# A change to a kernel

A Trainium2 kernel in raw Bass. Each change is traced through the code before it is run; then its result is given, and at the end why.

## The inputs

From the reference program:

~~~python
kernel_name = 'mk_gnn_ffn_d1_gnn_r8_6ed4af'
~~~

The reference program's inputs, by name, type and shape:

~~~text
x: float32 [6250, 256]
src: int32 [206250]
dst: int32 [206250]
L0_gnn_W: float32 [256, 256]
L0_gnn_a_src: float32 [8, 32]
L0_gnn_a_dst: float32 [8, 32]
L0_gnn_gamma: float32 [256]
L0_gnn_beta: float32 [256]
L0_ffn_gate_w: float32 [256, 16]
L0_ffn_gate_b: float32 [16]
L0_ffn_w1: float32 [16, 256, 512]
L0_ffn_b1: float32 [16, 512]
L0_ffn_w2: float32 [16, 512, 256]
L0_ffn_b2: float32 [16, 256]
L0_ffn_gamma: float32 [256]
L0_ffn_beta: float32 [256]
~~~

## The kernel

This version passes the check below. Parts that the changes do not touch are left out, as marked.

~~~python
from contextlib import ExitStack
import concourse.bass as bass
import numpy as np
from concourse import mybir
F32 = mybir.dt.float32
BF16 = mybir.dt.bfloat16
I32 = mybir.dt.int32
I16 = mybir.dt.int16
U32 = mybir.dt.uint32
ALU = mybir.AluOpType
ACT = mybir.ActivationFunctionType
AX = mybir.AxisListType
P = 128
N, D = 6250, 256
# ... lines 15 to 22 left out
YROW = D + 2
GRP = 7
NGRP = TILES // GRP
# ... lines 26 to 47 left out
SEGS = 2 * TILES + 1
# ... lines 49 to 51 left out
EXPERTS, FF = 16, 512
KD, KF = D // P, FF // P
# ... lines 54 to 57 left out
FFN_BODY = 4
FFN_LAG = 3
FFN_AHEAD = 3
FFN_SPARE = FFN_LAG + FFN_BODY + FFN_AHEAD
DROWS = PADFFN + FFN_SPARE * P
FFN_LIST = 128
LIST_AT = 4 * EXPERTS
DUMP = 2 * TILES * P
FFN_TILES = MAXFFN + FFN_LAG + FFN_BODY
MINFFN = 2 * N // P
WLOADS = ((0, 2), (2, 4), (4, 8), (8, 12), (12, 16))
# ... lines 69 to 86 left out
def build(nc, x, src, dst, W, a_src, a_dst, gamma, beta, gate_w, gate_b, w1, b1, w2, b2, fgamma, fbeta, out, stage=9):
    ctx = ExitStack()
    with ctx:
# ... lines 90 to 99 left out
        y_rows = nc.dram_tensor("y_rows", [(TILES + 1) * P, YROW], F32).ap()
# ... lines 101 to 103 left out
        ident = sb("ident", [P, P])
        zeroed = sem("zeroed")
        norms = Norms(sem)
        w_in = [sem(f"w_in{q}") for q in range(len(WLOADS))]
# ... lines 108 to 114 left out
        nmr = nsb("nmr", [P, TILES])
# ... lines 116 to 119 left out
        finish = Finish(nc, nodes, turn_taken, x_all, ident, rstd, nmr, gates, gw, gb, y_rows, listing)
        with ExitStack() as graph:
            acc = graph.enter_context(nc.sbuf_tensor("acc", [P, TILES, SUM], F32))
            finish.acc = acc
            with ExitStack() as first_tile, ExitStack() as edge:
# ... lines 125 to 133 left out
                with ExitStack() as lists:
# ... lines 135 to 144 left out
                    turn = lsb("turn", [P, SEGS + 1])
                    stage1(nc, x, src, dst, W, a_src, a_dst, table, src_pad, dst_pad, dst_half, x_all, acc, ident,
                           node_iota, node_id, neg_first, mean_var, rstd, nmr, norms, raw_sc, lo_f, lo_i,
                           chunk_range, unsorted, y_rows, listing, zeroed, finish, step_no, ones, turn)
                    opening = Opening(nc, first_tile, src_pad, dst_pad, dst_half, table, ident, lo_i, neg_main)
                    stage2(nc, opening, node_id, step_no, ones, turn, ident, table, schedule, zeroed, raw_sc, dst_tab, lo_f, chunk_range, unsorted, neg_first,
                           neg_main, counts, seg_max, finish, gamma, beta, gate_w, gate_b)
                    with nc.cleanup_on_exit():
                        bounds(nc, opening, table, schedule, src_pad, dst_pad, ident, node_iota, neg_first, dst_tab, dst_split,
                               counts, seg_max)
                        overflow(nc, opening, table, schedule, src_pad, dst_pad, acc, ident, node_iota, neg_first, dst_tab, counts)
                stage3(nc, opening, table, src_pad, dst_pad, dst_half, finish, node_iota, node_id, neg_main, dst_split, lo_i)
        w1_sb = right("w1_sb", [P, EXPERTS, KD, FF])
        w2_sb = right("w2_sb", [P, EXPERTS, KF, D])
        b1T = right("b1T", [P, EXPERTS, KF])
        put_all, get_all = right("put_all", [P, FFN_LIST], dt=I32), right("get_all", [P, FFN_LIST], dt=I32)
        expert_l, passes_i = right("expert_l", [1, FFN_LIST + 4], dt=I32), right("passes_i", [P, 2], dt=I32)
        second = right("second", [P, FFN_LIST])
        get_at, xt = right("get_at", [P, FFN_BODY], dt=I32), right("xt", [P, FFN_BODY, YROW])
        x_in = [sem(f"x5_in{i}") for i in range(FFN_BODY)]
        last_tiles(nc, finish, finish.base, listing, y_rows, w1, w2, b1, w1_sb, w2_sb, b1T, w_in, put_all, get_all,
                   expert_l, passes_i, second, get_at, xt, x_in, right, listers)
# ... lines 167 to 170 left out
        stage6(nc, b1T, b2, w1, w2, w1_sb, w2_sb, w_in, y_rows, chosen, ident, put_all, get_all, second, expert_l, passes_i, get_at, xt, x_in,
# ... lines 172 to 174 left out
def stage1(nc, x, src, dst, W, a_src, a_dst, table, src_pad, dst_pad, dst_half, x_all, acc, ident, node_iota, node_id,
           neg_first, mean_var, rstd, nmr, norms, raw_sc, lo_f, lo_i, chunk_range, unsorted, y_rows,
           listing, zeroed, finish, step_no, ones_2, turn):
    with ExitStack() as ctx:
# ... lines 179 to 215 left out
        xn = sb("xn", [P, GRP, D])
        xnT = sb("xnT", [P, GRP, D])
        rows = sb("rows", [P, GRP, D])
        ps_t = [pb(f"ps_t{i}", [P, 512]) for i in range(2)]
        ps_h = [pb(f"ps_h{i}", [P, 512]) for i in range(4)]
        x_in = [sem(f"x_in{i}") for i in range(NGRP)]
        w_in = sem("w_in")
# ... lines 223 to 251 left out
        def _(sp):
            def x_rows(g):
                t0 = g * GRP
                nt = GRP if g < NGRP - 1 else GRP - 1
                sp.dma_start(x_all[:, t0:t0 + nt, :],
                             x[t0 * P:(t0 + nt) * P, :].rearrange("(t p) d -> p t d", p=P)).then_inc(x_in[g], 16)
# ... lines 258 to 275 left out
            for g in range(2, NGRP):
                x_rows(g)
            sp.dma_start(x_all[0:LAST, FULL, :], x[FULL * P:N, :]).then_inc(x_in[NGRP - 1], 16)
            for it in range(1):
                for k in range(GRP):
                    sp.wait_ge(rows_ready, k + 1)
                    sp.dma_start(table[k * P:(k + 1) * P, 0:D], rows[:, k, :]).then_inc(rows_out[k], 16)
            with sp.Fori(1, NGRP) as it:
                for k in range(GRP):
                    sp.wait_ge(rows_ready, it * GRP + (k + 1))
                    sp.dma_start(table[bass.ds(it * (GRP * P) + k * P, P), 0:D], rows[:, k, :]).then_inc(rows_out[k], 16)
            sp.wait_ge(acc_zero, 1)
            sp.dma_start(y_rows[TILES * P:(TILES + 1) * P, :], acc[:, 0, 0:YROW]).then_inc(zeroed, 16)
            sp.dma_start(listing.rearrange("(p c) -> p c", p=P),
                         acc[:, :, :].rearrange("p t s -> p (t s)")[:, 0:DROWS // P]).then_inc(zeroed, 16)
            for k in range(GRP):
                sp.wait_ge(rows_out[k], 16 * NGRP)
            sp.wait_ge(edges_out, 48)
        @block.gpsimd
        def _(pool):
            pool.memset(ident[:, :], 0.0).then_inc(consts, 1)
            pool.memset(a_blk[:, :, :], 0.0).then_inc(consts, 1)
            pool.wait_ge(consts, 2)
            pool.affine_select(out=ident[:, :], in_=ident[:, :], compare_op=ALU.not_equal, fill=1.0, base=0,
# ... lines 300 to 317 left out
            pool.memset(turn[:, :], 1.0).then_inc(consts, 1)
            pool.wait_ge(consts, 13)
            pool.memset(turn[:, 0:1], 0.0).then_inc(consts, 1)
            pool.memset(turn[:, TILES:TILES + 1], -float(FULL)).then_inc(consts, 1)
            pool.memset(turn[:, TILES + 1:TILES + 2], 0.0).then_inc(consts, 1)
            pool.memset(turn[:, SEGS:SEGS + 1], 0.0).then_inc(consts, 1)
# ... lines 324 to 335 left out
        def _(act):
            act.dma_start(w_ext[:, :, 0:D], W.rearrange("(a p) n -> p a n", p=P)).then_inc(w_in, 16)
            act.dma_start(a_col[:, 0, :], a_src.rearrange("(a h) d -> (h d) a", a=2)).then_inc(w_in, 16)
            act.dma_start(a_col[:, 1, :], a_dst.rearrange("(a h) d -> (h d) a", a=2)).then_inc(w_in, 16)
            def root(g):
                act.wait_ge(norms.var_ready, g + 1)
                act.activation(rstd[:, g * GRP:(g + 1) * GRP], nmr[:, g * GRP:(g + 1) * GRP], ACT.Sqrt).then_inc(norms.std_ready, 1)
            def norm(g, k):
# ... lines 344 to 348 left out
                act.activation(xn[:, k, :], x_all[:, t, :], ACT.Identity,
                               bias=nmr[:, t:t + 1], scale=rstd[:, t:t + 1]).then_inc(xn_ready, 1)
            def turned(g, k):
# ... lines 352 to 355 left out
                act.activation(xnT[:, k, :], ps_t[t % 2][:, 0:D], ACT.Copy).then_inc(xnT_ready, 1)
            act.preload_act_table(ACT.Sqrt)
            for a in range(2):
                act.wait_ge(w_tr, a + 1)
                act.activation(w_T[:, a, :], ps_t[a][:, 0:D], ACT.Copy).then_inc(w_tr_copied, 1)
# ... lines 361 to 365 left out
            for g in range(NGRP):
                for k in range(GRP):
                    if k < GRP - 1:
                        norm(g, k + 1)
                    elif g < NGRP - 1:
                        norm(g + 1, 0)
                    turned(g, k)
                    if k == 2 and g < NGRP - 1:
# ... lines 374 to 376 left out
        def _(dve):
# ... lines 378 to 382 left out
            def feature_stats(g):
                dve.wait_ge(x_in[g], 16 if g < NGRP - 1 else 32)
                group_stats(dve, link, lambda k: x_all[:, g * GRP + k, :], stats, mv, spare, mean_var, g)
                dve.tensor_scalar(nmr[:, g * GRP:(g + 1) * GRP], mean_var[:, g * GRP:(g + 1) * GRP, 1], EPS, None,
                                  ALU.add).then_inc(norms.var_ready, 1)
            def feature_scale(g):
# ... lines 389 to 391 left out
                dve.scalar_tensor_tensor(nmr[:, at], mean_var[:, at, 0], -1.0, rstd[:, at], ALU.mult,
                                         ALU.mult).then_inc(norms.scale_ready, 1)
            def score_columns():
                dve.wait_ge(w_in, 48)
# ... lines 396 to 439 left out
            def first_edges():
# ... lines 441 to 446 left out
                for c in range(2):
                    dve.tensor_scalar(part_diag[0:TILES, c, :], ident[0:TILES, 0:TILES], parts[0:TILES, c:c + 1], None,
# ... lines 449 to 456 left out
            def projected(g, ks):
                for k in ks:
# ... lines 459 to 462 left out
                    dve.tensor_copy(rows[:, k, :], ps_h[k % 4][:, 0:D]).then_inc(rows_ready, 1)
# ... lines 464 to 502 left out
        def _(pe):
            pe.wait_ge(consts, 3)
            pe.wait_ge(w_in, 48)
            for j in range(2):
                for k in range(2):
                    last = pe.transpose(ps_t[j][:, k * P:(k + 1) * P], w_ext[:, k, j * P:(j + 1) * P], ident[:, :])
# ... lines 509 to 517 left out
            def turn(g, k):
                t = g * GRP + k
                pe.wait_ge(xn_ready, t + 1)
                if t >= 2:
                    pe.wait_ge(xnT_ready, t - 1)
                for a in range(2):
                    last = pe.transpose(ps_t[t % 2][:, a * P:(a + 1) * P], xn[:, k, a * P:(a + 1) * P], ident[:, :])
                last.then_inc(xn_tr, 1)
# ... lines 526 to 550 left out
            turn(0, 0)
            for g in range(NGRP):
                for k in range(GRP):
                    if k < GRP - 1:
                        turn(g, k + 1)
                    elif g < NGRP - 1:
                        turn(g + 1, 0)
# ... lines 558 to 561 left out
def stage2(nc, opening, node_id, step_no, ones, turn, ident, table, schedule, zeroed, raw_sc, dst_tab, lo_f, chunk_range, unsorted, neg_first, neg_main, counts,
           seg_max, finish, gamma, beta, gate_w, gate_b):
    with ExitStack() as ctx:
# ... lines 565 to 569 left out
        S = SEGS
        B = SEGS + 1
# ... lines 572 to 612 left out
        def _(act):
            opening.cast(act)
            opening.sources(act, ps_edges)
            act.wait_ge(main_ready, 1)
            opening.relative(act, ps_edges)
            opening.rows(act)
        @block.tensor
        def _(pe):
            pe.wait_ge(best_ready, 1)
            pe.transpose(ps_best[0:2 * HEADS, 0:P], best[:, :, :].rearrange("p a h -> p (a h)"), ident[:, :]).then_inc(best_turned, 1)
# ... lines 623 to 626 left out
        def _(dve):
# ... lines 628 to 633 left out
            dve.tensor_scalar(best_diag[:, :], ident[0:2 * HEADS, 0:2 * HEADS], best_col[:, 0:1], None, ALU.mult).then_inc(best_ready, 1)
# ... lines 635 to 665 left out
            link(dve.tensor_scalar(steps_i[:, :], steps_i[:, :], P.bit_length() - 1, None, ALU.arith_shift_right))
# ... lines 667 to 684 left out
            dve.tensor_scalar(counts[:, 0:1], counts[:, 0:1], QUAD.bit_length() - 1, None, ALU.arith_shift_right).then_inc(counts_ready, 1)
            dve.tensor_scalar(counts[:, 2:3], counts[:, 2:3], QUAD.bit_length() - 1, None, ALU.arith_shift_right).then_inc(counts_ready, 1)
            dve.tensor_scalar(counts[:, 1:2], counts[:, 1:2], 10, None, ALU.arith_shift_right).then_inc(counts_ready, 1)
# ... lines 688 to 691 left out
            def steps(v):
                return v.unsqueeze(2).to_broadcast([P, K, B])
            with dve.Fori(0, blocks) as b:
                link.loop(b, 0, 10)
                link(dve.tensor_tensor(ge[:, :, :], steps(step_no[:, :]), segments(first[:, :]), ALU.is_ge))
# ... lines 697 to 700 left out
                link(dve.tensor_tensor(at[:, :, :], ge[:, :, :], segments(turn[:, :]), ALU.mult))
# ... lines 702 to 723 left out
class Opening:
    def __init__(self, nc, ctx, src_pad, dst_pad, dst_half, table, ident, lo_i, neg_main):
# ... lines 726 to 729 left out
        self.src_pad, self.dst_pad, self.table, self.ident = src_pad, dst_pad, table, ident
# ... lines 731 to 747 left out
    def rows(self, act):
        act.wait_ge(self.row_in, 16)
        act.activation(self.hotT[:, :], self.dst_row[:, :], ACT.Abs, bias=self.neg_id[:, 0:1]).then_inc(self.apart_ready, 1)
        act.wait_ge(self.apart_ready, 1)
        act.activation(self.hotT[:, :], self.hotT[:, :], ACT.Relu, bias=1.0, scale=-1.0).then_inc(self.hotT_ready, 1)
# ... lines 753 to 755 left out
    def edges_up(self, pe, bank):
        pe.wait_ge(self.cast_ready, 1)
        pe.transpose(bank[:, D:D + 2 * WCH], self.edges_f[:, :], self.ident[0:2 * WCH, 0:2 * WCH]).then_inc(self.turned_up, 1)
    def sources(self, act, bank):
        act.wait_ge(self.turned_up, 1)
        for g in range(NG):
            act.activation(self.idx[g][:, :], bank[:, D + GSTART[g]:D + GSTART[g] + GROUPS[g]], ACT.Copy).then_inc(self.idx_ready, 1)
    def relative(self, act, bank):
        act.activation(self.rel[:, :], bank[:, D + WCH:D + 2 * WCH], ACT.Identity,
                       bias=self.neg_main[:, 0:1]).then_inc(self.rel_ready, 1)
    def gathers(self, pool, g):
        pool.wait_ge(self.idx_ready, g + 1)
        for k in range(GROUPS[g]):
            pool.indirect_dma_start(self.gat[:, GSTART[g] + k, :], None, self.table,
                                    bass.IndirectOffsetOnAxis(ap=self.idx[g][:, k:k + 1], axis=0)).then_inc(self.landed[g], 16)
class Steps:
    def __init__(self, nc, ctx, name, schedule, src_pad, dst_pad):
# ... lines 773 to 780 left out
        self.done, self.sp_turn = sem("step_done"), sem("sp_turn")
# ... lines 782 to 785 left out
    def fetch(self, sp, q):
        sp.dma_start(self.row[:, :], self.schedule[bass.ds(q >> ((ROWSTEPS // QUAD).bit_length() - 1), 1), :]).then_inc(self.row_in, 16)
        sp.wait_ge(self.row_in, q * 16 + 16)
        sp.sem_inc(self.sp_turn, 1)
        for k in range(QUAD):
            pos = sp.value_load(self.row[0:1, bass.ds(self.place(q, k), 1)], min_val=0, max_val=E)
            for to, of in ((self.src_i, self.src_pad), (self.dst_i, self.dst_pad)):
                sp.dma_start(to[:, k:k + 1], of[bass.ds(pos, P)].rearrange("(p e) -> p e", e=1)).then_inc(self.edges_in, 16)
        sp.wait_ge(self.done, q * QUAD + QUAD)
        sp.sem_inc(self.sp_turn, 1)
def bounds(nc, opening, table, schedule, src_pad, dst_pad, ident, node_iota, neg_first, dst_tab, dst_split, counts, seg_max):
    with ExitStack() as ctx:
# ... lines 798 to 830 left out
        def _(sp):
            steps = step_count(sp)
            with sp.If(steps > 0):
                with sp.Fori(0, steps) as it:
                    each.fetch(sp, it)
                sp.sem_inc(each.sp_turn, 1)
        @block.gpsimd
        def _(pool):
            opening.gathers(pool, 1)
            steps = step_count(pool)
            with pool.If(steps > 0):
                with pool.Fori(0, steps) as it:
                    pool.wait_ge(each.edges_in, it * (32 * QUAD) + 32 * QUAD)
                    pool.sem_inc(pool_turn, 1)
                    for k in range(QUAD):
                        pool.indirect_dma_start(gat[:, k, :], None, table,
                                                bass.IndirectOffsetOnAxis(ap=each.src_i[:, k:k + 1], axis=0)).then_inc(landed[k], 16)
        @block.tensor
        def _(pe):
            steps = step_count(pe)
            with pe.If(steps > 0):
                pe.wait_ge(ones_ready, 1)
                with pe.Fori(0, steps) as it:
                    for k in range(QUAD):
                        n = it * QUAD + k + 1
                        pe.wait_ge(hot_ready, n)
                        pe.transpose(ps_hot[:, 0:P], hot[:, :], ident[:, :]).then_inc(hot_tr, 1)
# ... lines 858 to 864 left out
        def _(dve):
            link = Chain(dve, dve_chain)
            dve.memset(ones[:, :], 1.0).then_inc(ones_ready, 1)
            steps = step_count(dve)
            with dve.If(steps > 0):
                def heads(v):
                    return v.unsqueeze(1).to_broadcast([P, HEADS // 2, P])
                def step(it, k):
# ... lines 873 to 881 left out
                    dve.tensor_tensor(diag[:, :, :], ident[:, :].unsqueeze(1).to_broadcast([P, HEADS, P]),
# ... lines 883 to 893 left out
                with dve.Fori(0, steps) as it:
# ... lines 895 to 910 left out
def overflow(nc, opening, table, schedule, src_pad, dst_pad, acc, ident, node_iota, neg_first, dst_tab, counts):
    with ExitStack() as ctx:
# ... lines 913 to 945 left out
        def _(sp):
            with sp.Fori(0, step_count(sp)) as it:
                each.fetch(sp, it)
        @block.gpsimd
        def _(pool):
            opening.gathers(pool, 2)
            with pool.Fori(0, step_count(pool)) as it:
                pool.wait_ge(each.edges_in, it * (32 * QUAD) + 32 * QUAD)
                pool.sem_inc(pool_turn, 1)
                for k in range(QUAD):
                    pool.indirect_dma_start(gat[:, k, :], None, table,
                                            bass.IndirectOffsetOnAxis(ap=each.src_i[:, k:k + 1], axis=0)).then_inc(landed[k], 16)
# ... lines 958 to 966 left out
        def _(pe):
            def step(it, k):
# ... lines 969 to 971 left out
                pe.transpose(ps_hot[:, 0:P], hot[:, :], ident[:, :]).then_inc(hot_tr, 1)
# ... lines 973 to 1008 left out
def stage3(nc, opening, table, src_pad, dst_pad, dst_half, finish, node_iota, node_id, neg_main, dst_split, lo_i):
    with ExitStack() as ctx:
# ... lines 1011 to 1024 left out
        ps_t = pb("ps_t_f", [P, 512])
# ... lines 1026 to 1035 left out
        pool_turn = sp_turn = finish.turn_taken
# ... lines 1037 to 1046 left out
        def over_tiles(eng, body, link=None):
# ... lines 1048 to 1057 left out
        def _(sp):
            def window(t):
                return sp.value_load(lo_i[0:1, bass.ds(t, 1)], min_val=0, max_val=E)
            def edges(t):
                lo = window(t)
                sp.wait_ge(cast_ready, t)
                sp.sem_inc(sp_turn, 1)
# ... lines 1065 to 1067 left out
            def tile(t, head, old, last=False):
                if not head:
                    lo = window(t)
                    sp.wait_ge(hotT_ready, t)
                    sp.sem_inc(sp_turn, 1)
# ... lines 1073 to 1075 left out
                if old >= 3:
                    finish.record(sp, t - 3, sp_turn)
            over_tiles(sp, tile)
        @block.gpsimd
        def _(pool):
            def tile(t, head, old, last=False):
# ... lines 1082 to 1084 left out
                for g in range(NG):
# ... lines 1086 to 1089 left out
                    for k in range(groups[g]):
# ... lines 1091 to 1093 left out
                        pool.indirect_dma_start(gat[:, GSTART[g] + k, :], None, table,
                                                bass.IndirectOffsetOnAxis(ap=idx[g][:, k:k + 1], axis=0)).then_inc(landed[g], 16)
            over_tiles(pool, tile)
        @block.scalar
        def _(act):
            act.preload_act_table(ACT.Exp)
            def rows(t):
                act.wait_ge(row_in, t * 16 + 16)
                act.wait_ge(look_done, t * NG)
                act.activation(hotT[:, :], dst_row[:, :], ACT.Abs, bias=neg_id[:, bass.ds(t, 1)]).then_inc(apart_ready, 1)
                act.wait_ge(apart_ready, t + 1)
                act.activation(hotT[:, :], hotT[:, :], ACT.Relu, bias=1.0, scale=-1.0).then_inc(hotT_ready, 1)
# ... lines 1106 to 1109 left out
            def sources(t, g):
                act.wait_ge(turned_up, t + 1)
                act.wait_ge(landed[g], t * (16 * GROUPS[g]))
                act.activation(idx[g][:, :], ps_t[:, D + GSTART[g]:D + GSTART[g] + GROUPS[g]], ACT.Copy).then_inc(idx_ready, 1)
            def relative(t):
                act.wait_ge(hot_ready, t * NG)
                act.activation(rel[:, :], ps_t[:, D + WCH:D + 2 * WCH], ACT.Identity,
                               bias=neg_main[:, bass.ds(t, 1)]).then_inc(rel_ready, 1)
            def tile(t, head, old, last=False):
# ... lines 1119 to 1125 left out
                for g in range(NG):
# ... lines 1127 to 1130 left out
                    if g == 1 and old >= 2:
                        finish.norm_outer(act, t - 2)
                        finish.turned(act, t - 2, ps_t)
# ... lines 1134 to 1138 left out
                    if g == NG - 1 and not last:
                        rows(t + 1)
# ... lines 1141 to 1145 left out
                    if not last:
                        sources(t + 1, g)
# ... lines 1148 to 1153 left out
        def _(pe):
            by_chunk = hotT[:, :].rearrange("n (j p) -> n j p", p=P)
            def edges_up(t):
                pe.wait_ge(cast_ready, t + 1)
                pe.wait_ge(rel_ready, t)
                pe.transpose(ps_t[:, D:D + 2 * WCH], edges_f[:, :],
                             finish.ident[0:2 * WCH, 0:2 * WCH]).then_inc(turned_up, 1)
# ... lines 1161 to 1183 left out
            def tile(t, head, old, last=False):
                if not last:
                    edges_up(t + 1)
                for g in range(NG):
# ... lines 1188 to 1194 left out
                    if g == 0 and old >= 2:
                        finish.turn(pe, t - 2, ps_t)
# ... lines 1197 to 1261 left out
        last = dve.bn_stats(stats[:, k, :], source(k))
# ... lines 1263 to 1265 left out
        last = dve.bn_aggr(mv[:, k, :], stats[:, k, :])
# ... lines 1267 to 1272 left out
class Finish:
    def __init__(self, nc, ctx, turn_taken, x_all, ident, rstd, nmr, gates, gw, gb, y_rows, lists):
# ... lines 1275 to 1278 left out
        self.x_all, self.acc, self.ident, self.rstd, self.nmr = x_all, None, ident, rstd, nmr
        self.gates, self.gw, self.gb, self.y_rows, self.lists = gates, gw, gb, y_rows, lists
        self.gam_sb, self.bet_sb = sb("gam", [P, D]), sb("bet", [P, D])
        self.xn, self.num, self.z, self.low = sb("xn_f", [P, D]), sb("num", [P, SUM]), sb("z", [P, D]), sb("low", [P, D])
# ... lines 1283 to 1290 left out
        self.ones_sq, self.before = sb("ones_sq", [P, P], BF16), sb("before", [P, P], BF16)
# ... lines 1292 to 1314 left out
        self.sent, self.listed = sem("sent"), sem("listed")
# ... lines 1316 to 1348 left out
    def x(self, a):
        return one(self.x_all[:, bass.ds(a, 1), :])
# ... lines 1351 to 1353 left out
    def average(self, dve, link, a):
# ... lines 1355 to 1361 left out
        link(dve.tensor_tensor(num, num, self.xn[:, :], ALU.add))
# ... lines 1363 to 1386 left out
    def scale_outer(self, dve, link, a):
        dve.wait_ge(self.std2_ready, a + 1)
        link(dve.reciprocal(self.rstd[:, bass.ds(a, 1)], self.std2[:, :]))
        dve.scalar_tensor_tensor(self.nmr[:, bass.ds(a, 1)], self.mv2[:, 0:1], -1.0, self.rstd[:, bass.ds(a, 1)],
                                 ALU.mult, ALU.mult).then_inc(self.scale2_ready, 1)
    def choose(self, dve, link, a, ps_route, c=0):
# ... lines 1393 to 1405 left out
    def place(self, dve, link, a, ps_route, iota):
# ... lines 1407 to 1419 left out
        if not (isinstance(a, int) and a == 0):
# ... lines 1421 to 1447 left out
    def scatter(self, pool, a, n):
        m = LAST if a == FULL else P
        pool.wait_ge(self.spots_ready, n + 1)
        for c in range(2):
            pool.indirect_dma_start(self.lists.rearrange("(r e) -> r e", e=1),
                                    bass.IndirectOffsetOnAxis(ap=self.at_i[0:m, n, c:c + 1], axis=0),
# ... lines 1454 to 1457 left out
    def norm_inner(self, act, a):
        if not (isinstance(a, int) and a == 0):
            act.wait_ge(self.var1_ready, a)
        act.activation(self.xn[:, :], self.x(a), ACT.Identity, bias=self.nmr[:, bass.ds(a, 1)],
                       scale=self.rstd[:, bass.ds(a, 1)]).then_inc(self.xn_ready, 1)
    def root_inner(self, act, a):
        act.wait_ge(self.var1_ready, a + 1)
        act.activation(self.std1[:, :], self.var1[:, :], ACT.Sqrt).then_inc(self.std1_ready, 1)
    def root_outer(self, act, a):
        act.wait_ge(self.var2_ready, a + 1)
        act.activation(self.std2[:, :], self.var2[:, :], ACT.Sqrt).then_inc(self.std2_ready, 1)
    def centre(self, act, a):
        act.wait_ge(self.scale1_ready, a + 1)
        act.activation(self.z[:, :], self.num[:, 0:D], ACT.Identity, bias=self.nmr1[:, :],
                       scale=self.rstd1[:, :]).then_inc(self.z_ready, 1)
# ... lines 1473 to 1483 stand in the diff
        act.activation(self.yT[:, :], ps_t[:, 0:D], ACT.Copy).then_inc(self.yT_ready, 1)
# ... lines 1485 to 1494 stand in the diff
        if shared and not (isinstance(a, int) and a == 0):
            pe.wait_ge(self.list_ready, a)
        for d in range(KD):
            pe.matmul(ps_route[:, 0:EXPERTS], self.yT[:, d * P:(d + 1) * P], self.gw[:, d, :], start=(d == 0), stop=False)
        pe.matmul(ps_route[:, 0:EXPERTS], self.ones_row[:, :], self.gb[:, :], start=False, stop=True).then_inc(self.logits_done, 1)
    def ranks(self, pe, a, ps_route):
        pe.wait_ge(self.both_ready, a + 1)
        pe.matmul(ps_route[:, EXPERTS:2 * EXPERTS], self.before[:, :], self.both_h[:, :], start=True, stop=True)
        pe.matmul(ps_route[:, 2 * EXPERTS:3 * EXPERTS], self.ones_sq[:, :], self.both_h[:, :],
                  start=True, stop=True).then_inc(self.ranks_done, 1)
    def fill(self, pe, a, ps_route):
        pe.wait_ge(self.entries, a * 2 + 2)
        for c in range(2):
# ... lines 1508 to 1517 stand in the diff
        self.keep(sp, a, turn)
        sp.wait_ge(self.list_ready, a + 1)
        sp.sem_inc(turn, 1)
        self.keep_gates(sp, a)
        for e in range(EXPERTS):
            at = sp.value_load(self.base_i[0:1, e:e + 1], min_val=0, max_val=DROWS - P)
            sp.dma_start(self.lists[bass.ds(at, P)].unsqueeze(0), self.list_f[e:e + 1, :]).then_inc(self.listed, 16)
def load_weights(eng, q, w1, w2, w1_sb, w2_sb, w_in):
    e = slice(*WLOADS[q])
    eng.dma_start(w1_sb[:, e, :, :].rearrange("p e a f -> p (e a) f"),
                  w1[e, :, :].rearrange("e (a p) f -> p (e a) f", p=P)).then_inc(w_in[q], 16)
    eng.dma_start(w2_sb[:, e, :, :].rearrange("p e a f -> p (e a) f"),
                  w2[e, :, :].rearrange("e (a p) f -> p (e a) f", p=P)).then_inc(w_in[q], 16)
def last_tiles(nc, finish, base, lists, y_rows, w1, w2, b1, w1_sb, w2_sb, b1T, w_in, put_all, get_all,
               expert_l, passes_i, second, get_at, xt, x_in, right, listers):
    with ExitStack() as ctx:
# ... lines 1534 to 1541 left out
        ident = finish.ident
        tile_of, region = right("tile_of", [P, 1], listers), right("region", [P, X1], listers)
        lane, spare_id = right("lane5", [P, P], listers), right("spare_id", [P, P], listers)
        ps_t = pb("ps_t_l", [P, 512])
# ... lines 1546 to 1556 left out
        owner = sb("owner5", [P, 1])
        mine = sb("mine5", [P, X1])
        part = sb("part5", [P, 2, X1])
        found = sb("found5", [P, 2])
        row_f = sb("row_f5", [P, 1])
        row_i = sb("row_i5", [P, 1], I32)
        held = sb("held5", [P, 1])
        ids_f = sb("ids_f", [P, P])
        here = sb("here5", [P, P])
        passes_f = sb("passes_f", [P, 1])
        b1_in = sem("b1_in")
        consts, dve_chain = sem("consts5"), sem("dve_chain_l")
        steps, turned, ids_in = sem("steps5"), sem("turned5"), sem("ids_in")
        sp_turn = pool_turn = finish.turn_taken
        block = ctx.enter_context(nc.Block(no_gpsimd_drain=True))
        a, b = FULL - 1, FULL
# ... lines 1573 to 1584 stand in the diff
                finish.keep_gates(sp, t)
        @block.gpsimd
        def _(pool):
            pool.iota(tile_of[:, :], pattern=[[0, 1]], base=0, channel_multiplier=1,
                      allow_small_or_imprecise_dtypes=True).then_inc(consts, 1)
            pool.iota(region[:, :], pattern=[[CAP, X1]], base=0, channel_multiplier=0,
                      allow_small_or_imprecise_dtypes=True).then_inc(consts, 1)
            pool.iota(lane[:, :], pattern=[[1, P]], base=0, channel_multiplier=0,
                      allow_small_or_imprecise_dtypes=True).then_inc(consts, 1)
            pool.iota(spare_id[:, :], pattern=[[2, P]], base=DUMP, channel_multiplier=0,
                      allow_small_or_imprecise_dtypes=True).then_inc(consts, 1)
            pool.wait_ge(finish.listed, 16 * EXPERTS * (a - 1))
            for n in range(3):
                finish.scatter(pool, a - 1 + n, n)
            pool.wait_ge(steps, 1)
            pool.wait_ge(finish.put, 96)
            pool.sem_inc(pool_turn, 1)
            pool.indirect_dma_start(ids_f[:, :], None, lists.rearrange("(r e) -> r e", e=P),
                                    bass.IndirectOffsetOnAxis(ap=row_i[:, 0:1], axis=0)).then_inc(ids_in, 16)
            pool.wait_ge(finish.sent, 16 * TILES)
# ... lines 1605 to 1613 stand in the diff
            finish.root_outer(act, a)
            finish.centre(act, b)
            finish.norm_outer(act, a)
            act.preload_act_table(ACT.Exp)
            finish.turned(act, a, ps_t)
# ... lines 1619 to 1625 stand in the diff
            finish.odds(act, b, 1)
            act.wait_ge(turned, 1)
            act.activation(b1T[:, :, :].rearrange("p e a -> p (e a)"), ps_b1[:, 0:EXPERTS * KF], ACT.Copy)
        @block.tensor
# ... lines 1630 to 1636 stand in the diff
            pe.wait_ge(b1_in, 16)
            pe.transpose(ps_b1[:, 0:EXPERTS * KF], b1_rows[:, :],
                         ident[0:EXPERTS * KF, 0:EXPERTS * KF]).then_inc(turned, 1)
            pe.wait_ge(steps, 2)
            pe.transpose(ps_ids[0:1, P:2 * P], owner[:, 0:1], ident[:, :]).then_inc(turned, 1)
            pe.wait_ge(steps, 3)
            pe.transpose(ps_ids[:, 0:P], ids_f[:, :], ident[:, :]).then_inc(turned, 1)
        @block.vector
        def _(dve):
            link = Chain(dve, dve_chain)
            finish.scale_inner(dve, link, b)
            finish.scale_outer(dve, link, a)
            finish.affine(dve, link, ps_affine)
            finish.lift(dve, link, b)
            finish.spots_of_listed(dve, link)
            finish.join(dve, link, b)
# ... lines 1653 to 1663 left out
            link(dve.tensor_scalar(need_i[:, :], need_i[:, :], P.bit_length() - 1, None, ALU.arith_shift_right))
# ... lines 1665 to 1674 left out
            link(dve.scalar_tensor_tensor(row_f[:, :], found[:, 0:1], 1.0 / P, tile_of[:, :], ALU.mult, ALU.add))
            dve.tensor_scalar(row_i[:, :], row_f[:, :], float(DROWS // P - 1), None, ALU.min).then_inc(steps, 1)
            finish.weigh(dve, link, a, b)
            link(dve.tensor_scalar(passes_f[:, :], begin[:, EXPERTS:X1], float(FFN_LAG + FFN_BODY - 1), None, ALU.add))
            link(dve.tensor_copy(passes_i[:, 0:1], passes_f[:, :]))
            link(dve.tensor_scalar(passes_i[:, 0:1], passes_i[:, 0:1], FFN_BODY.bit_length() - 1, None, ALU.arith_shift_right))
            link(dve.tensor_scalar(passes_i[:, 1:2], passes_i[:, 0:1], float(FFN_BODY), -float(FFN_LAG), ALU.mult, ALU.add))
            link(dve.tensor_reduce(owner[:, :], mine[:, 1:X1], AX.X, ALU.add))
            dve.tensor_scalar(owner[:, :], owner[:, :], float(EXPERTS - 1), None, ALU.min).then_inc(steps, 1)
            link(dve.scalar_tensor_tensor(held[:, :], tile_of[:, :], -float(P), found[:, 1:2], ALU.mult, ALU.add))
            link(dve.tensor_scalar(here[:, :], lane[:, :], held[:, 0:1], None, ALU.is_lt))
            dve.wait_ge(turned, 2)
            dve.tensor_copy(expert_l[0:1, 4:L + 4], ps_ids[0:1, P:2 * P])
            dve.wait_ge(ids_in, 16)
            link(dve.tensor_tensor(ids_f[:, :], ids_f[:, :], spare_id[:, :], ALU.subtract))
            link(dve.tensor_tensor(ids_f[:, :], ids_f[:, :], here[:, :], ALU.mult))
# ... lines 1691 to 1698 stand in the diff
    with ExitStack() as ctx:
        def sb(name, shape, dt=F32):
            return ctx.enter_context(nc.sbuf_tensor(name, shape, dt))
        def pb(name, shape, dt=F32):
            return ctx.enter_context(nc.psum_tensor(name, shape, dt))
        def sem(name):
            return ctx.enter_context(nc.semaphore(name))
        B = FFN_BODY
        b2_t = sb("b2_t", [P, B, D])
        put_at = sb("put_at", [P, B], I32)
        gate = sb("gate", [P, B])
        minus_y = sb("minus_y", [P, 2, D])
        xT = sb("xT", [P, 2, D])
        w1_t = sb("w1_t", [P, 2, KD, FF])
        hidT = sb("hidT", [P, 2, FF])
        o_sb = sb("o_sb", [P, 2, D])
# ... lines 1715 to 1718 left out
        get_ready = sem("get_ready")
        put_ready = sem("put_ready")
        x_tr = sem("x_tr")
# ... lines 1722 to 1724 left out
        hT_ready = sem("hT_ready")
        o_done = sem("o_done")
        o_added = sem("o_added")
        o_ready = sem("o_ready")
        o_out = sem("o_out")
        gate_ready = sem("gate_ready")
        pool_turn = act_turn = turn_taken
        w_ready = sem("w_ready")
        block = ctx.enter_context(nc.Block(no_gpsimd_drain=True))
        MAXPASS = (MAXFFN + FFN_LAG + B - 1) // B
        def pass_count(eng):
            return eng.value_load(passes_i[0:1, 0:1], min_val=3, max_val=MAXPASS)
        def expert(eng, i, back):
            return eng.value_load(expert_l[0:1, bass.ds(i + (4 - back), 1)], min_val=0, max_val=EXPERTS - 1)
        @block.sync
        def _(sp):
# ... lines 1741 to 1766 stand in the diff
                if not (isinstance(i, int) and i == 0):
                    pool.wait_ge(o_out, i * 16)
                pool.sem_inc(pool_turn, 1)
                pool.indirect_dma_start(chosen, bass.IndirectOffsetOnAxis(ap=put_at[:, s:s + 1], axis=0),
                                        o_sb[:, o, :], None).then_inc(o_out, 16)
# ... lines 1772 to 1778 stand in the diff
                    fetch((k + FFN_AHEAD) % B, it * B + k + FFN_AHEAD, False)
            pool.wait_ge(o_out, delivered * 16)
            for k in range(B):
                pool.wait_ge(x_in[k], passes * 16 + (16 if k < FFN_AHEAD else 0))
            pool.sem_inc(pool_turn, 1)
        @block.scalar
        def _(act):
            act.preload_act_table(ACT.Relu)
            passes = pass_count(act)
            def load_b2(s, i, e):
                act.dma_start(b2_t[:, s, :], b2[bass.ds(e, 1), :].to_broadcast([P, D])).then_inc(b2_in[s], 16)
            def step(k, i, head):
                s = k % 2
                act.wait_ge(x_tr, i + 1)
                if not (head and i < 2):
                    act.wait_ge(h_done, i - 1)
                act.activation(xT[:, s, :], ps_x[s][:, 0:D], ACT.Copy).then_inc(xT_ready, 1)
                if not (head and i < 2):
# ... lines 1797 to 1799 left out
                    for j in range(KF):
                        last = act.activation(hidT[:, s, j * P:(j + 1) * P], ps_ht[s][:, j * P:(j + 1) * P], ACT.Relu,
                                              bias=b1T[:, bass.ds(e, 1), j:j + 1].rearrange("p a b -> p (a b)"))
# ... lines 1803 to 1817 left out
        def _(pe):
            passes = pass_count(pe)
            def step(k, i, head):
                s, o = k % 2, 1 - k % 2
                pe.wait_ge(x_in[k], 16 * (i // B + 1) if head else (i - k) * (16 // B) + 16)
                if not (head and i < 2):
                    pe.wait_ge(xT_ready, i - 1)
                for a in range(KD):
                    last = pe.transpose(ps_x[s][:, a * P:(a + 1) * P], xt[:, k, a * P:(a + 1) * P], ident[:, :])
                last.then_inc(x_tr, 1)
# ... lines 1828 to 1837 left out
                if not (head and i < 3):
# ... lines 1839 to 1842 left out
                    for j in range(KF):
                        last = pe.matmul(ps_o[o][:, 0:D], hidT[:, o, j * P:(j + 1) * P],
                                         w2_sb[:, bass.ds(e, 1), j, :].rearrange("p a b -> p (a b)"),
# ... lines 1846 to 1853 left out
        def _(dve):
            passes = pass_count(dve)
            def sources(s, i):
                dve.tensor_copy(get_at[:, s:s + 1], get_all[:, bass.ds(i, 1)]).then_inc(get_ready, 1)
            def first_weight(k, i, head, back):
                if not (head and i < 2):
                    dve.wait_ge(h_done, i - 1)
                e = expert(dve, i - back, -back)
                dve.wait_ge(w_ready, (e >> 1) + 1)
                dve.tensor_copy(w1_t[:, k % 2, :, :], one4(w1_sb[:, bass.ds(e, 1), :, :])).then_inc(w1_ready, 1)
            def step(k, i, head):
                o = 1 - k % 2
                if not (head and i < 3):
                    if not (head and i < 5):
                        dve.wait_ge(o_out, (i - 4) * 16)
                    dve.tensor_copy(put_at[:, (k - 3) % B:(k - 3) % B + 1], put_all[:, bass.ds(i - 3, 1)]).then_inc(put_ready, 1)
                    dve.wait_ge(b2_in[(k - 3) % B], 16 * ((i - 3) // B + 1) if head else (i - 3 - (k - 3) % B) * (16 // B) + 16)
                    dve.wait_ge(o_done, i - 2)
                    dve.tensor_tensor(o_sb[:, o, :], ps_o[o][:, 0:D], b2_t[:, (k - 3) % B, :], ALU.add).then_inc(o_added, 1)
                    dve.wait_ge(o_added, i - 2)
# ... lines 1874 to 1880 stand in the diff
                    if not (head and i < 3):
                        dve.wait_ge(o_ready, i - 2)
                    dve.scalar_tensor_tensor(gate[:, b:b + 1], xt[:, b, D + 1:YROW], second[:, bass.ds(i - 1, 1)], xt[:, b, D:D + 1],
# ... lines 1884 to 1890 stand in the diff
                    dve.tensor_tensor(x_all[:, (i - 1) * GRP:i * GRP, :], x_all[:, (i - 1) * GRP:i * GRP, :],
                                      spread_tiles(param[:, :]), ALU.add)
            first_weight(0, 0, True, 0)
            for i in range(2 * B):
                step(i % B, i, True)
            with dve.Fori(2, passes) as it:
                for k in range(B):
                    step(k, it * B + k, False)
def stage7(nc, gam, scale_in, chosen, out, x_all):
    with ExitStack() as ctx:
        def sb(name, shape, dt=F32):
            return ctx.enter_context(nc.sbuf_tensor(name, shape, dt))
        def sem(name):
            return ctx.enter_context(nc.semaphore(name))
        SIZE = (3, 5, 7, 7, 7, 7, 7, 4, 2)
        AT = (0, 3, 8, 15, 22, 29, 36, 43, 47, TILES)
# ... lines 1907 to 1916 left out
        ps_norm = [ctx.enter_context(nc.psum_tensor(f"ps_norm{b}", [P, MOST + 1, D], F32)) for b in range(2)]
# ... lines 1918 to 1952 left out
        def _(act):
            def norm(g):
# ... lines 1955 to 1957 left out
                for k in range(SIZE[g]):
                    t = AT[g] + k
                    rows = rows_in(t)
                    act.activation(ps_norm[g % 2][0:rows, k, :], back[0:rows, t, 0, :], ACT.Identity,
                                   bias=nmr_g[0:rows, k:k + 1], scale=rstd_g[0:rows, k:k + 1]).then_inc(norm_ready, 1)
# ... lines 1963 to 1985 left out
        def _(dve):
            link = Chain(dve, dve_chain)
            def sums(g):
# ... lines 1989 to 1992 left out
                for k in range(SIZE[g]):
                    rows = rows_in(AT[g] + k)
                    dve.bn_stats(stats[0:rows, k, :], back[0:rows, AT[g] + k, 0, :]).then_inc(stats_read, 1)
# ... lines 1996 to 2007 left out
            def finish(g):
                rows = ps_norm[g % 2][:, 0:SIZE[g], :]
# ... lines 2010 to 2012 left out
                link(dve.tensor_tensor(rows, rows, spread_tiles(gam[:, :], SIZE[g]), ALU.mult))
                if g >= 2:
                    dve.wait_ge(out_sent[g % 2], 16 * (g // 2))
                dve.tensor_tensor(normed[:, g % 2, 0:SIZE[g], :], rows, x_all[:, AT[g]:AT[g + 1], :], ALU.add).then_inc(out_ready, 1)
# ... lines 2017 to 2039 left out
~~~

## The check

Each version is built for the chip and then run in the instruction-level simulator with its race detector on. The run must end, and the outputs must be finite and agree with the reference within bounds. A version can fail by a data race, a semaphore race, a deadlock, NaN or inf, wrong values, a read of memory that it has not written, or a refusal by the build. The simulator fills memory that was never written with NaN and refuses most reads of bytes that still belong to an earlier tile.

## Change 1, to the kernel above

~~~diff
--- before.py
+++ after.py
@@ -1473,11 +1473,11 @@
     def lower(self, act, a):
         act.wait_ge(self.low_ready, a + 1)
         act.activation(self.low[:, :], self.low[:, :], ACT.Exp).then_inc(self.exp_ready, 1)
-    def norm_outer(self, act, a):
+    def norm_outer(self, act, a, y=None):
         act.wait_ge(self.scale2_ready, a + 1)
-        if not (isinstance(a, int) and a == 0):
+        if y is None and not (isinstance(a, int) and a == 0):
             act.wait_ge(self.sent, a * 16)
-        act.activation(self.y[:, :], self.x(a), ACT.Identity, bias=self.nmr[:, bass.ds(a, 1)],
+        act.activation((self.y if y is None else y)[:, :], self.x(a), ACT.Identity, bias=self.nmr[:, bass.ds(a, 1)],
                        scale=self.rstd[:, bass.ds(a, 1)]).then_inc(self.y_ready, 1)
     def turned(self, act, a, ps_t):
         act.wait_ge(self.y_tr, a + 1)
@@ -1485,10 +1485,10 @@
     def odds(self, act, a, c=0):
         act.wait_ge(self.diff_ready, a + 1)
         act.activation(self.ediff[:, c:c + 1], self.diff[:, c:c + 1], ACT.Exp).then_inc(self.ediff_ready, 1)
-    def turn(self, pe, a, ps_t):
+    def turn(self, pe, a, ps_t, y=None):
         pe.wait_ge(self.y_ready, a + 1)
         for d in range(KD):
-            last = pe.transpose(ps_t[:, d * P:(d + 1) * P], self.y[:, d * P:(d + 1) * P], self.ident[:, :])
+            last = pe.transpose(ps_t[:, d * P:(d + 1) * P], (self.y if y is None else y)[:, d * P:(d + 1) * P], self.ident[:, :])
         last.then_inc(self.y_tr, 1)
     def vote(self, pe, a, ps_route, shared=True):
         pe.wait_ge(self.yT_ready, a + 1)
@@ -1508,10 +1508,10 @@
             last = pe.matmul(ps_route[0:EXPERTS, LIST_AT:LIST_AT + P], self.named[:, c, :], self.spots[:, c, :],
                              start=(c == 0), stop=(c == 1))
         last.then_inc(self.list_done, 1)
-    def keep(self, sp, a, turn):
+    def keep(self, sp, a, turn, y=None):
         sp.wait_ge(self.y_ready, a + 1)
         sp.sem_inc(turn, 1)
-        sp.dma_start(self.y_rows[bass.ds(a * P, P), 0:D], self.y[:, :]).then_inc(self.sent, 16)
+        sp.dma_start(self.y_rows[bass.ds(a * P, P), 0:D], (self.y if y is None else y)[:, :]).then_inc(self.sent, 16)
     def keep_gates(self, sp, a):
         sp.dma_start(self.y_rows[bass.ds(a * P, P), D:YROW], one(self.gates[:, bass.ds(a, 1), :])).then_inc(self.gates_out, 16)
     def record(self, sp, a, turn):
@@ -1573,12 +1573,11 @@
         @block.sync
         def _(sp):
             finish.keep(sp, a - 1, sp_turn)
+            finish.keep_gates(sp, a - 1)
             sp.dma_start(b1_rows[:, :], b1.rearrange("e (a p) -> (e a) p", p=P)).then_inc(b1_in, 16)
+            finish.keep(sp, a, sp_turn)
             load_weights(sp, 0, w1, w2, w1_sb, w2_sb, w_in)
-            finish.keep_gates(sp, a - 1)
-            finish.keep(sp, a, sp_turn)
-            finish.keep(sp, b, sp_turn)
-            load_weights(sp, 1, w1, w2, w1_sb, w2_sb, w_in)
+            finish.keep(sp, b, sp_turn, finish.xn)
             sp.wait_ge(finish.gates_ready, 1)
             sp.sem_inc(sp_turn, 1)
             for t in (a, b):
@@ -1605,9 +1604,9 @@
             pool.wait_ge(finish.gates_out, 16 * TILES)
             pool.wait_ge(steps, 4)
             pool.sem_inc(pool_turn, 1)
-            for i in range(FFN_AHEAD):
+            for i in range(FFN_BODY):
                 pool.indirect_dma_start(xt[:, i, :], None, y_rows,
-                                        bass.IndirectOffsetOnAxis(ap=get_at[:, i:i + 1], axis=0)).then_inc(x_in[i], 16)
+                                        bass.IndirectOffsetOnAxis(ap=get_all[:, i:i + 1], axis=0)).then_inc(x_in[i], 16)
         @block.scalar
         def _(act):
             finish.root_inner(act, b)
@@ -1619,7 +1618,7 @@
             finish.lower(act, b)
             act.preload_act_table(ACT.Sqrt)
             finish.root_outer(act, b)
-            finish.norm_outer(act, b)
+            finish.norm_outer(act, b, finish.xn)
             finish.turned(act, b, ps_t)
             act.preload_act_table(ACT.Exp)
             finish.odds(act, a)
@@ -1630,7 +1629,7 @@
         def _(pe):
             finish.turn(pe, a, ps_t)
             finish.vote(pe, a, ps_route[0])
-            finish.turn(pe, b, ps_t)
+            finish.turn(pe, b, ps_t, finish.xn)
             finish.ranks(pe, a, ps_route[0])
             finish.vote(pe, b, ps_route[1], shared=False)
             finish.ranks(pe, b, ps_route[1])
@@ -1691,8 +1690,8 @@
             dve.tensor_tensor(ids_f[:, :], ids_f[:, :], spare_id[:, :], ALU.add).then_inc(steps, 1)
             dve.wait_ge(turned, 3)
             link(dve.tensor_copy(put_all[:, :], ps_ids[:, 0:P]))
-            dve.tensor_scalar(get_at[:, 0:FFN_AHEAD], put_all[:, 0:FFN_AHEAD], 1, None, ALU.arith_shift_right).then_inc(steps, 1)
-            link(dve.tensor_scalar(get_all[:, :], put_all[:, :], 1, None, ALU.arith_shift_right))
+            dve.tensor_scalar(get_all[:, :], put_all[:, :], 1, None, ALU.arith_shift_right).then_inc(steps, 1)
+            dve.wait_ge(steps, 4)
             link(dve.scalar_tensor_tensor(second[:, :], get_all[:, :], -2.0, put_all[:, :], ALU.mult, ALU.add))
 def stage6(nc, b1T, b2, w1, w2, w1_sb, w2_sb, w_in, y_rows, chosen, ident, put_all, get_all, second, expert_l, passes_i, get_at, xt, x_in,
            turn_taken, fbeta, fgamma, param, scale_in, x_all):
@@ -1741,26 +1740,30 @@
             sp.dma_start(param[:, :], fbeta.unsqueeze(0).to_broadcast([P, D])).then_inc(scale_in, 16)
             sp.wait_ge(w_in[0], 32)
             sp.sem_inc(w_ready, 1)
-            for k in range(FFN_AHEAD):
+            for k in range(B):
                 sp.wait_ge(x_in[k], 16)
-            for q in range(2, len(WLOADS)):
-                load_weights(sp, q, w1, w2, w1_sb, w2_sb, w_in)
+            load_weights(sp, 1, w1, w2, w1_sb, w2_sb, w_in)
             for q in range(1, len(WLOADS)):
+                if q + 1 < len(WLOADS):
+                    load_weights(sp, q + 1, w1, w2, w1_sb, w2_sb, w_in)
                 sp.wait_ge(w_in[q], 32)
                 sp.sem_inc(w_ready, (WLOADS[q][1] - WLOADS[q][0]) // 2)
-            sp.wait_ge(get_ready, NGRP + 2)
+            sp.wait_ge(get_ready, NGRP + 2 - FFN_BODY)
             sp.dma_start(param[:, :], fgamma.unsqueeze(0).to_broadcast([P, D])).then_inc(scale_in, 16)
         @block.gpsimd
         def _(pool):
             passes = pass_count(pool)
             delivered = pool.value_load(passes_i[0:1, 1:2], min_val=3 * B - FFN_LAG, max_val=MAXPASS * B - FFN_LAG)
             def fetch(s, i, head):
-                pool.wait_ge(get_ready, i - FFN_AHEAD + 1)
                 if not head:
-                    pool.wait_ge(x_tr, i - B + 1)
+                    pool.wait_ge(get_ready, i - (B + FFN_AHEAD) + 1)
+                pool.wait_ge(x_tr, i - B + 1)
+                if head:
+                    pool.wait_ge(gate_ready, i - B + 1)
                 pool.sem_inc(pool_turn, 1)
+                rows = get_all[:, i:i + 1] if head else get_at[:, s:s + 1]
                 pool.indirect_dma_start(xt[:, s, :], None, y_rows,
-                                        bass.IndirectOffsetOnAxis(ap=get_at[:, s:s + 1], axis=0)).then_inc(x_in[s], 16)
+                                        bass.IndirectOffsetOnAxis(ap=rows, axis=0)).then_inc(x_in[s], 16)
             def deliver(s, o, i):
                 pool.wait_ge(put_ready, i + 1)
                 pool.wait_ge(o_ready, i + 1)
@@ -1772,7 +1775,8 @@
             for i in range(B):
                 if i >= FFN_LAG:
                     deliver((i - FFN_LAG) % B, (i - FFN_LAG) % 2, i - FFN_LAG)
-                fetch((i + FFN_AHEAD) % B, i + FFN_AHEAD, i + FFN_AHEAD < B)
+                if i + FFN_AHEAD >= B:
+                    fetch((i + FFN_AHEAD) % B, i + FFN_AHEAD, True)
             with pool.Fori(1, passes) as it:
                 for k in range(B):
                     deliver((k - FFN_LAG) % B, (k - FFN_LAG) % 2, it * B + (k - FFN_LAG))
@@ -1874,7 +1878,8 @@
                     dve.wait_ge(gate_ready, i - 2)
                     dve.scalar_tensor_tensor(o_sb[:, o, :], o_sb[:, o, :], gate[:, (k - 3) % B:(k - 3) % B + 1],
                                              minus_y[:, o, :], ALU.mult, ALU.subtract).then_inc(o_ready, 1)
-                first_weight(k + 1, i + 1, head and i < 1, 1)
+                if not head or i < 1:
+                    first_weight(k + 1, i + 1, head, 1)
                 if not (head and i < 1):
                     b = (k - 1) % B
                     dve.wait_ge(x_tr, i)
@@ -1884,7 +1889,10 @@
                                              ALU.mult, ALU.add)
                     dve.scalar_tensor_tensor(minus_y[:, o, :], xt[:, b, 0:D], second[:, bass.ds(i - 1, 1)], xt[:, b, 0:D],
                                              ALU.mult, ALU.subtract).then_inc(gate_ready, 1)
-                sources((k + FFN_AHEAD) % B, i + FFN_AHEAD)
+                if head and i >= 1:
+                    first_weight(k + 1, i + 1, False, 1)
+                if not (head and i < B):
+                    sources((k + FFN_AHEAD) % B, i + FFN_AHEAD)
                 if head and 1 <= i <= NGRP:
                     if i == 1:
                         dve.wait_ge(scale_in, 16)
~~~

### Trace

1. The hunks in order.
- `norm_outer` gains `y`. With `y` given it writes that buffer and skips the `sent` wait.
- `turn` (PE) and `keep` (SP) gain the same argument.
- SP of `last_tiles`: `keep_gates(a-1)` moves up, `load_weights(0)` moves behind `keep(a)`, `keep(b)` reads `finish.xn`, and `load_weights(1)` goes.
- Pool of `last_tiles`: four gathers instead of three, with offsets from `get_all`.
- ACT and PE of `last_tiles`: tile b goes through `finish.xn`.
- DVE of `last_tiles`: `get_all` now carries `steps` 4, and `get_at` is no longer written.
- SP of `stage6`: waits on four `x_in`, loads 1 to 4 interleaved with waits, and a new `get_ready` threshold.
- Pool of `stage6`: new `fetch` waits and offsets, and no fetch of tile 3.
- DVE of `stage6`: in head steps from 1 on, `first_weight` follows the gate. `sources` starts at step 4.

2. Is `finish.xn` alive and free for tile b = 48? It is created on one line with `num`, `z` and `low`; `centre` reads `num` for tile b in the same block, so its lifetime reaches there. Its printed reader is `link(dve.tensor_tensor(num, num, self.xn[:, :], ALU.add))` in `average`. `norm_outer(act, b, finish.xn)` waits `scale2_ready >= 49`, raised by `scale_outer(b)`, which depends on the normalised sum of tile b and is later on DVE. Thus the read precedes the overwrite. The bodies of `affine` and `join` are left out; nothing printed there names `xn`.

3. Readers of the new value: PE `turn(b)` waits `y_ready >= 49`, raised by the write itself, and SP `keep(b)` waits the same. Both name `finish.xn`. Shape [P, D] matches `y`. `ps_t` is overwritten by `turn(b)` only after ACT has passed `turned(a)`, which stands before `norm_outer(b)` on ACT's queue; the skill page on PSUM calls that queue strict FIFO. This closes.

4. What did the dropped `sent >= 48*16` wait protect? It kept `y` from being overwritten while `keep(a)` was reading it. Tile b no longer writes `y`. Can two DMAs on `sent` now be confused? `keep(a)` and `keep(b)` may overlap, and the Trainium skill's DMA page warns that intermediate counts are then ambiguous. The remaining wait is `pool.wait_ge(finish.sent, 16 * TILES)` = 784, the sum of all 49, so it needs both in full. `norm_outer(a)` waits 47*16, and `keep(a)` is issued only after that write, so its increments cannot help meet it.

5. SP order in `last_tiles`. Between `keep(a-1)` and the old place of `keep_gates(a-1)` there were only DMA starts, with no wait, so the move loses no ordering for `gates[a-1]`. For a and b the `gates_ready` wait remains before the loop. `load_weights(0)` now starts behind `y_ready >= 48`, and its waiter is in `stage6`, so no cycle arises.

6. `get_all` and `steps`. The increments are `row_i` 1, `owner` 2, `ids_f` 3 and `get_all` 4. Pool waits 4 and then uses `get_all[:, i:i + 1]` for i = 0 to 3: written, int32, under that name. DVE's own read for `second` has `dve.wait_ge(steps, 4)` in front, replacing the chain link. `put_all` was linked before `get_all` read it. Row ids stop at `DUMP`/2 + 127 = 49*128 + 127 = 6399, inside the 6400 rows of `y_rows`. Slot 3 of `xt` is part of the tensor whose slots 0 to 2 were already filled here. Nobody rewrites `get_all` later.

7. Pool head of `stage6` by hand. i = 0: nothing. i = 1: `fetch(0, 4, True)` waits `x_tr >= 1` and `gate_ready >= 1`. i = 2: tile 5 waits 2 and 2. i = 3: deliver 0, then tile 6 waits 3 and 3. Slot 0's readers are the PE transpose of tile 0 (`x_tr` 1) and DVE's gate and `minus_y` instructions of step 1, the second of which raises `gate_ready` 1. The gate instruction is earlier on DVE's strict FIFO, and a starting next op waits for the pipe to drain. Both readers are therefore finished. Offsets `get_all[:, 4:5]` to `6:7` are written.

8. Loop fetches. `it` = 1, k = 0: tile 7 waits `get_ready >= 7 - 7 + 1` = 1 and `x_tr >= 4`. DVE first calls `sources` at step 4, with slot 3 and tile 7, making `get_ready` 1, after the gate of tile 3 in that step. Tile 8 waits 2, raised at step 5 after the gate of tile 4. Last tile 4p+2, for p passes: wait 4p-4; DVE has run `sources` at steps 4 to 4p-1, which is 4p-4 times. Exact.

9. Can `sources` overwrite an offset column still in use? Column 3 is rewritten at step 8 for tile 11. That step first passes `dve.wait_ge(x_tr, i)` with i = 8, so tile 7 has been transposed and its gather has landed. The first writes, at steps 4 to 7, have no earlier reader, since the opening gathers now use `get_all`.

10. `x_in` totals. Slots 0 to 2: one opening gather, one head gather, p-1 loop gathers, giving p+1. Slot 3: one opening, p-1 loop, giving p. The tail waits `passes * 16 + 16` for k < 3 and `passes * 16` for k = 3, which match. SP's `x_in[3] >= 16` is met by the gather from `last_tiles`. A second gather into any slot needs `x_tr` of its old tile, hence the first full 16.

11. Weights. SP loads 1, then 2 and waits for 1, loads 3 and waits for 2, loads 4 and waits for 3, then waits for 4: each of the five groups is loaded once and has its own semaphore. `w_ready` grows 1, 2, 4, 6, 8, matching `(e >> 1) + 1`. None of these steps waits on DVE.

12. Reordered `first_weight`. Step 0: tile 1 with `head` True, no `h_done` wait, as before. Steps 1 to 7: exactly once, after the gate, with False, waiting `h_done >= i`. Loop steps: in the old place with False. Could the gate, now first, block? It needs `x_tr >= i`, the transpose of tile i-1, plus `o_ready >= i-2` raised earlier on DVE. Tiles 0 to 3 are prefetched. Tile 4 needs gate 1 from step 1, while DVE first needs its transpose at step 4, through `o_done >= 2`, which PE raises behind it. Pool's deliver 0 needs `o_ready` 1 from step 3, which precedes anything needing tile 6. No cycle. The gate's operands need `x_tr`, not `h_done`, for `xt`.

13. `param`. The x_all additions run in steps 1 to 7, behind `sources` of each step. `get_ready` 5 is raised at step 8 (steps 4, 5, 6, 7, 8), so the addition of step 7 has passed. `NGRP + 2 - FFN_BODY` = 5. At least three passes exist, so step 8 exists.

14. Weighing: buffers, counts and the new offset source agree at first, middle and last trips. The riskiest access is the early refill of `xt` slot 0 for tile 4, and `pool.wait_ge(gate_ready, i - B + 1)` together with the `x_tr` wait closes it. The remaining doubt is an unseen use of `finish.xn` in left-out lines. The forecast is a pass.

Verdict before the run: it passes the check (chance of passing: 88 in 100).

### Result

The version passed the check. It also gave the right result on a Trainium2 chip.

## Why change 1 passed

A near version failed with a data race:

~~~text
RaceCondition: Single-core race (core 0)
READ(xt) without proper synchronization with prior op WRITE(xt) that updates x5_in0 to 32, but this READ only waited on x5_in0 >= 16. The prior op is SDMA packets on SWDGE queue 0 (qPoolDynamic) engines 0,1,2,3,4,5,6,7,8,9,10,11,12,13,14,15 (#1677 on engine 0).
Prior Instruction I-5446 :  PL DMACopy out=[dt.float32@xt_set:[[1032, 128], [1, 258]]] in=[dt.float32@y_rows_set:[[258, 6400], [1, 258]], dt.int32@get_all_set+4:[[128, 128], [1, 1]], R[Pool_last_index_5444]] queue=qPoolDynamic mode=Copy oob_is_err=True cce_op=AluOpType.bypass single_packet=False ant_dge_precooked=False  update:S[x5_in0]+=16
[cut]
~~~

From that version to this one:

~~~diff
--- before.py
+++ after.py
@@ -1759,4 +1759,6 @@
                     pool.wait_ge(get_ready, i - (B + FFN_AHEAD) + 1)
                 pool.wait_ge(x_tr, i - B + 1)
+                if head:
+                    pool.wait_ge(gate_ready, i - B + 1)
                 pool.sem_inc(pool_turn, 1)
                 rows = get_all[:, i:i + 1] if head else get_at[:, s:s + 1]
@@ -1877,5 +1879,6 @@
                     dve.scalar_tensor_tensor(o_sb[:, o, :], o_sb[:, o, :], gate[:, (k - 3) % B:(k - 3) % B + 1],
                                              minus_y[:, o, :], ALU.mult, ALU.subtract).then_inc(o_ready, 1)
-                first_weight(k + 1, i + 1, head and i < 1, 1)
+                if not head or i < 1:
+                    first_weight(k + 1, i + 1, head, 1)
                 if not (head and i < 1):
                     b = (k - 1) % B
@@ -1887,4 +1890,6 @@
                     dve.scalar_tensor_tensor(minus_y[:, o, :], xt[:, b, 0:D], second[:, bass.ds(i - 1, 1)], xt[:, b, 0:D],
                                              ALU.mult, ALU.subtract).then_inc(gate_ready, 1)
+                if head and i >= 1:
+                    first_weight(k + 1, i + 1, False, 1)
                 if not (head and i < B):
                     sources((k + FFN_AHEAD) % B, i + FFN_AHEAD)
~~~

The weakest place is the early refill of `xt` slot 0 with tile 4. Slot 0 has two kinds of reader: PE's transpose of tile 0, covered by `x_tr`, and DVE's gate and `minus_y` instructions in step 1, which `x_tr` does not cover.

In the kernel before the change, `pool.wait_ge(get_ready, i - FFN_AHEAD + 1)` covered DVE. For tile 4 it needed `get_ready` 2, raised by `sources` at step 1, behind that step's two reads of `xt`. The change removes that wait from the head fetches and puts `pool.wait_ge(gate_ready, i - B + 1)` in its place; `minus_y` raises it.

The near version has only `x_tr` in the head. Its message shows the result: the gather from `get_all_set+4`, tile 4's column, takes `x5_in0` to 32 while a read of `xt` has waited only for 16. The reader is not named; likely it is one of the two DVE instructions of step 1.

Loop fetches keep `get_ready >= i - 6`. Tile 7 waits for 1, raised at step 4 behind the gate of tile 3.

The rule, from the code and the message: a gather may refill a slot only when every reader of the old tile is ordered before it, on each engine.

The trace in hindsight. The forecast was right. Step 7 decided it, with step 8 for the loop.

Step 7 gives one wrong reason: "a starting next op waits for the pipe to drain". The Trainium skill's VectorE page adds that a next op that is not held starts earlier. Slot 0 rests on `gate_ready` being raised by `minus_y`, the later of the two reads on DVE's in-order queue.

Step 13 says "behind `sources` of each step"; steps 1 to 3 call no `sources`. Its count of 5 at step 8 stands.

The other counts recompute: 784, 6399, 4p-4, p+1 and p. Step 2 rested partly on left-out lines of `affine` and `join`; the simulator pass and the chip's right result leave no sign of a use of `finish.xn` there.

To carry over. When a prefetch stops waiting on a semaphore because its offsets come from elsewhere, list every engine that reads the old contents of the slot, and check that a remaining or new wait covers each one.
